# A change to a kernel

A Trainium2 kernel in raw Bass. Each change is traced through the code before it is run; then its result is given, and at the end why.

## The kernel

This version passes the check below.

~~~python
from contextlib import ExitStack
import math
import concourse.bass as bass
from concourse import mybir
F32 = mybir.dt.float32
BF16 = mybir.dt.bfloat16
I32 = mybir.dt.int32
ALU = mybir.AluOpType
ACT = mybir.ActivationFunctionType
AX = mybir.AxisListType.X
P = 128
TILES = 4
GE = TILES * P
WIN = 64
UNROLL = 4
LN2 = math.log(2.0)
EXP_MAX = 2.0 ** 60
CUTOFF = 10.0
EPS = 1e-5
LN_EXP_TABLE = 6
def positive(count):
    return not isinstance(count, int) or count > 0
def gnn_resnorm_kernel(nc, x, xT, attrT, src, dst, dst_groups, edge_weight,
                       aw_W, aw_b, m1_W, m1_b, m2_W, m2_b, o1_W, o1_b, o2_W, o2_b, out):
    N, F = out.shape
    NP = x.shape[0]
    NTILES = NP // P
    AR = attrT.shape[0]
    G = m1_W.shape[0]
    KF = F // P
    NT = src.shape[1]
    NG = NT // TILES
    NWIN = NP // WIN
    UNITS = (NTILES + 1) // 2
    CHUNKS = (NTILES + TILES - 1) // TILES
    assert KF == 2 and NG % UNROLL == 0 and N + WIN <= NP + WIN and NWIN * WIN == NP
    with ExitStack() as ctx:
        def sb(name, shape, dt=F32):
            return ctx.enter_context(nc.sbuf_tensor(name, shape, dt))
        def sem(name):
            return ctx.enter_context(nc.semaphore(name))
        psum = ctx.enter_context(nc.psum_tensor("psum", [P, 8, 512], F32))
        u1 = [psum[:, 2 * b:2 * b + 2, :] for b in range(2)]
        u2 = [psum[:, 4 + 2 * b:6 + 2 * b, :] for b in range(2)]
        win_sum = [psum[:, 2 * b, 0:KF * WIN].rearrange("p (k n) -> p k n", k=KF) for b in range(2)]
        lo_bc, hi_bc = psum[:, 2, 0:NG], psum[:, 3, 0:NG]
        h1_table = nc.dram_tensor("h1_table", (NP, F), F32, kind="Internal").ap()
        aw_sb = sb("aw_sb", [P, KF, F])
        m1_sb = sb("m1_sb", [P, F])
        m2_sb = sb("m2_sb", [P, KF, F])
        o1_sb = sb("o1_sb", [P, KF, F])
        o2_sb = sb("o2_sb", [P, KF, F])
        aw_bias = sb("aw_bias", [P, F])
        o2_bias = sb("o2_bias", [P, F])
        o1_bias = sb("o1_bias", [P, KF])
        o1_bias_ln2 = sb("o1_bias_ln2", [P, KF])
        m2_bias = sb("m2_bias", [P, F])
        m2_rest = sb("m2_rest", [P, 2, F])
        m2_part = sb("m2_part", [P, 3, F], BF16)
        m2_bias_rows = sb("m2_bias_rows", [P, 2, F], BF16)
        ones_bf = sb("ones_bf", [P, P], BF16)
        src_sb = sb("src_sb", [P, NT], I32)
        dst_sb = sb("dst_sb", [P, NT], I32)
        rel = sb("rel", [P, NT])
        cut = sb("cut", [P, NT])
        turns = sb("turns", [P, NT], I32)
        dst_g = sb("dst_g", [NG, GE], I32)
        ident = sb("ident", [P, P])
        iota_i = sb("iota_i", [P, WIN], I32)
        iota = sb("iota", [P, WIN])
        span_ends = sb("span_ends", [NG, 2])
        ends_wide = sb("ends_wide", [NG, 2, P])
        base = sb("base", [P, NG])
        span = sb("span", [P, NG])
        widest = sb("widest", [P, 1])
        base_i = sb("base_i", [P, NG], I32)
        widest_i = sb("widest_i", [P, 1], I32)
        rel_slow = sb("rel_slow", [P, TILES])
        att = sb("att", [P, 2, 2 * GE])
        e1 = sb("e1", [P, 2, KF * GE])
        a1 = sb("a1", [P, 2, KF * GE])
        e2 = sb("e2", [P, 2, TILES * F])
        msg = sb("msg", [P, 4, TILES * F])
        idx_now = sb("idx_now", [P, 4, TILES], I32)
        sel = sb("sel", [P, 2, TILES, WIN])
        agg = sb("agg", [P, KF, NP + WIN])
        xT_sb = sb("xT_sb", [P, KF, NP])
        h1_sb = sb("h1_sb", [P, NTILES, F])
        z = sb("z", [P, NTILES, F])
        stats = sb("stats", [P, NTILES, 6])
        mv = sb("mv", [P, NTILES, 2])
        var_eps = sb("var_eps", [P, NTILES])
        rstd0 = sb("rstd0", [P, NTILES])
        rstd = sb("rstd", [P, NTILES])
        newton = sb("newton", [P, NTILES])
        half_pi = sb("half_pi", [P, 1])
        half_one = sb("half_one", [P, 1])
        dst_loaded = sem("dst_loaded")
        edge_loaded = sem("edge_loaded")
        bias_loaded = sem("bias_loaded")
        m1_loaded = sem("m1_loaded")
        m2_loaded = sem("m2_loaded")
        aw_loaded = sem("aw_loaded")
        o_loaded = sem("o_loaded")
        XT_CUTS = [0, 768, 1536, 2304, NP]
        xT_loaded = [sem(f"xT_loaded{i}") for i in range(4)]
        x_loaded = sem("x_loaded")
        att_loaded = [sem(f"att_loaded{i}") for i in range(2)]
        consts_ready = sem("consts_ready")
        zeros_ready = sem("zeros_ready")
        setup_step = sem("setup_step")
        ends_ready = sem("ends_ready")
        ends_spread = sem("ends_spread")
        windows_ready = sem("windows_ready")
        m2_bias_ready = sem("m2_bias_ready")
        turns_ready = sem("turns_ready")
        sin_done = sem("sin_done")
        cut_ready = sem("cut_ready")
        h1_done = sem("h1_done")
        h1_ready = sem("h1_ready")
        h1_stored = sem("h1_stored")
        xb_ready = sem("xb_ready")
        m1_done = sem("m1_done")
        exp1_done = sem("exp1_done")
        clamp1_done = sem("clamp1_done")
        ln1_done = sem("ln1_done")
        a1_ready = sem("a1_ready")
        m2_done = sem("m2_done")
        exp2_done = sem("exp2_done")
        clamp2_done = sem("clamp2_done")
        ln2_done = sem("ln2_done")
        wf_ready = sem("wf_ready")
        idx_ready = sem("idx_ready")
        gathered = [sem(f"gathered{i}") for i in range(4)]
        msg_ready = sem("msg_ready")
        sel_ready = sem("sel_ready")
        win_done = sem("win_done")
        agg_added = sem("agg_added")
        slow_rel = sem("slow_rel")
        slow_sel = sem("slow_sel")
        slow_win = sem("slow_win")
        slow_added = sem("slow_added")
        o1_done = sem("o1_done")
        oexp_done = sem("oexp_done")
        oclamp_done = sem("oclamp_done")
        oln_done = sem("oln_done")
        t_ready = sem("t_ready")
        o2_done = sem("o2_done")
        out_step = sem("out_step")
        z_ready = sem("z_ready")
        var_ready = sem("var_ready")
        lnv_done = sem("lnv_done")
        rstd0_ready = sem("rstd0_ready")
        y_ready = sem("y_ready")
        stored = sem("stored")
        block = ctx.enter_context(nc.Block())
        def chunk_tiles(c):
            return min(TILES, NTILES - TILES * c)
        @block.sync
        def _(sp):
            sp.dma_start(dst_g[:, :], dst_groups).then_inc(dst_loaded, 16)
            sp.dma_start(aw_sb[:, :, :], aw_W.rearrange("(k p) f -> p k f", p=P)).then_inc(aw_loaded, 16)
            xT_v = xT.rearrange("(k p) n -> p k n", p=P)
            for i in range(4):
                a, b = XT_CUTS[i], XT_CUTS[i + 1]
                sp.dma_start(xT_sb[:, :, a:b], xT_v[:, :, a:b]).then_inc(xT_loaded[i], 16)
                if i == 0:
                    sp.dma_start(dst_sb[:, :], dst).then_inc(edge_loaded, 16)
                    sp.dma_start(cut[:, :], edge_weight).then_inc(edge_loaded, 16)
                    sp.dma_start(src_sb[:, :], src).then_inc(edge_loaded, 16)
                    sp.dma_start(aw_bias[:, :], aw_b.partition_broadcast(P)).then_inc(bias_loaded, 16)
                    sp.dma_start(m2_bias[:, :], m2_b.partition_broadcast(P)).then_inc(bias_loaded, 16)
                    sp.dma_start(o2_bias[:, :], o2_b.partition_broadcast(P)).then_inc(bias_loaded, 16)
                    sp.dma_start(o1_bias[:, :], o1_b).then_inc(bias_loaded, 16)
            sp.wait_ge(zeros_ready, 2)
            sp.dma_start(m1_sb[0:G, :], m1_W).then_inc(m1_loaded, 16)
            sp.dma_start(m1_sb[G:G + 1, :], m1_b.rearrange("(a f) -> a f", a=1)).then_inc(m1_loaded, 16)
            for c in range(2):
                sp.dma_start(att[0:AR, c, :], attrT[:, c * 2 * GE:(c + 1) * 2 * GE]).then_inc(att_loaded[c], 16)
            sp.dma_start(m2_sb[:, :, :], m2_W.rearrange("(k p) f -> p k f", p=P)).then_inc(m2_loaded, 16)
            for u in range(UNITS):
                n = min(2, NTILES - 2 * u)
                sp.wait_ge(h1_ready, u + 1)
                sp.dma_start(h1_table[u * 2 * P:(u * 2 + n) * P, :].rearrange("(t p) f -> p t f", p=P),
                             h1_sb[:, 2 * u:2 * u + n, :]).then_inc(h1_stored, 16)
            sp.dma_start(z[:, :, :], x.rearrange("(t p) f -> p t f", p=P)).then_inc(x_loaded, 16)
            sp.dma_start(o1_sb[:, :, :], o1_W.rearrange("(k p) f -> p k f", p=P)).then_inc(o_loaded, 16)
            sp.dma_start(o2_sb[:, :, :], o2_W.rearrange("(k p) f -> p k f", p=P)).then_inc(o_loaded, 16)
            with sp.Fori(1, NG // UNROLL) as q:
                for k in range(2):
                    sp.wait_ge(m1_done, q * 4 + (2 * k - 2))
                    sp.dma_start(att[0:AR, k, :], attrT[:, bass.ds((q * 2 + k) * 2 * GE, 2 * GE)])\
                      .then_inc(att_loaded[k], 16)
            for c in range(CHUNKS):
                sp.wait_ge(y_ready, c + 1)
                full = min(chunk_tiles(c), N // P - TILES * c)
                if full > 0:
                    sp.dma_start(out[c * GE:c * GE + full * P, :].rearrange("(t p) f -> p t f", p=P),
                                 z[:, TILES * c:TILES * c + full, :]).then_inc(stored, 16)
                if full < chunk_tiles(c):
                    sp.dma_start(out[N // P * P:N, :], z[0:N % P, N // P, :]).then_inc(stored, 16)
            stores = sum((min(chunk_tiles(c), N // P - TILES * c) > 0)
                         + (min(chunk_tiles(c), N // P - TILES * c) < chunk_tiles(c)) for c in range(CHUNKS))
            sp.wait_ge(stored, 16 * stores)
        @block.gpsimd
        def _(pool):
            pool.memset(ident[:, :], 0.0).then_inc(consts_ready, 1)
            pool.wait_ge(consts_ready, 1)
            pool.affine_select(out=ident[:, :], in_=ident[:, :], compare_op=ALU.not_equal, fill=1.0, base=0,
                               pattern=[[-1, P]], channel_multiplier=1).then_inc(consts_ready, 1)
            pool.iota(iota_i[:, :], [[1, WIN]], base=0, channel_multiplier=0).then_inc(consts_ready, 1)
            pool.wait_ge(edge_loaded, 48)
            def copy_indices(g, k):
                pool.tensor_copy(idx_now[:, k, :], src_sb[:, bass.ds(g * TILES, TILES)]).then_inc(idx_ready, 1)
            def gather(g, k, last=False):
                if positive(g - 3):
                    pool.wait_ge(win_done, g - 3)
                if positive(g - 2):
                    pool.wait_ge(msg_ready, g - 2)
                pool.wait_ge(idx_ready, g + 1)
                if not last:
                    copy_indices(g + 1, (k + 1) % 4)
                for j in range(TILES):
                    pool.indirect_dma_start(msg[:, k, j * F:(j + 1) * F], None, h1_table,
                                            bass.IndirectOffsetOnAxis(idx_now[:, k, j:j + 1], 0))\
                        .then_inc(gathered[k], 16)
            copy_indices(0, 0)
            pool.wait_ge(h1_stored, 16 * UNITS)
            for k in range(4):
                gather(k, k)
            with pool.Fori(1, NG // UNROLL - 1) as q:
                for k in range(4):
                    gather(q * UNROLL + k, k)
            for k in range(4):
                gather(NG - UNROLL + k, k, last=(k == 3))
            pool.wait_ge(x_loaded, 16)
            pool.wait_ge(bias_loaded, 64)
            for t in range(NTILES):
                last = pool.tensor_tensor(z[:, t, :], z[:, t, :], o2_bias[:, :], ALU.add)
            last.then_inc(xb_ready, 1)
        @block.scalar
        def _(act):
            act.wait_ge(turns_ready, 1)
            nc.scalar.activation(cut[:, :], cut[:, :], ACT.Abs).then_inc(sin_done, 1)
            act.wait_ge(sin_done, 1)
            nc.scalar.activation(cut[:, :], cut[:, :], ACT.Sin, bias=half_pi[:, 0:1],
                                 scale=-math.pi / (2 * CUTOFF)).then_inc(sin_done, 1)
            act.add_instruction(mybir.InstLoadActFuncSet(name=nc.get_next_instruction_name(),
                                                         act_func_set_id=LN_EXP_TABLE, ins=[], outs=[]))
            def exp1(g, k):
                b = k % 2
                act.wait_ge(m1_done, g + 1)
                if positive(g - 1):
                    act.wait_ge(a1_ready, g - 1)
                nc.scalar.activation(e1[:, b, :], u1[b], ACT.Exp).then_inc(exp1_done, 1)
            def ln1(g, k):
                b = k % 2
                act.wait_ge(clamp1_done, g + 1)
                nc.scalar.activation(e1[:, b, :], e1[:, b, :], ACT.Ln, bias=half_one[:, 0:1], scale=0.5)\
                  .then_inc(ln1_done, 1)
            def exp2(g, k):
                b = k % 2
                act.wait_ge(m2_done, g + 1)
                if positive(g - 1):
                    act.wait_ge(msg_ready, g - 1)
                nc.scalar.activation(e2[:, b, :], u2[b], ACT.Exp).then_inc(exp2_done, 1)
            def ln2(g, k):
                b = k % 2
                act.wait_ge(clamp2_done, g + 1)
                nc.scalar.activation(e2[:, b, :], e2[:, b, :], ACT.Ln, bias=half_one[:, 0:1], scale=0.5)\
                  .then_inc(ln2_done, 1)
            def step(s, k):
                edge = isinstance(s, int)
                if not edge or 0 <= s - 1 < NG:
                    exp2(s - 1, k - 1)
                if not edge or s + 1 < NG:
                    exp1(s + 1, k + 1)
                if not edge or 0 <= s - 1 < NG:
                    ln2(s - 1, k - 1)
                if not edge or s + 1 < NG:
                    ln1(s + 1, k + 1)
            exp1(0, 0)
            ln1(0, 0)
            for s in range(UNROLL):
                step(s, s)
            with act.Fori(1, NG // UNROLL - 1) as q:
                for k in range(UNROLL):
                    step(q * UNROLL + k, k)
            for s in range(NG - UNROLL, NG + 2):
                step(s, s)
            def o_exp(c):
                n = chunk_tiles(c) * P
                act.wait_ge(o1_done, c + 1)
                if c >= 2:
                    act.wait_ge(t_ready, c - 1)
                for h in range(KF):
                    last = nc.scalar.activation(e1[:, c % 2, h * GE:h * GE + n], u1[c % 2][:, h, 0:n], ACT.Exp,
                                                bias=o1_bias[:, h:h + 1])
                    if h == KF - 1:
                        last.then_inc(oexp_done, 1)
            def o_ln(c):
                n = chunk_tiles(c) * P
                act.wait_ge(oclamp_done, c + 1)
                ev = e1[:, c % 2, :].rearrange("p (h n) -> p h n", h=KF)[:, :, 0:n]
                nc.scalar.activation(ev, ev, ACT.Ln, bias=half_one[:, 0:1], scale=0.5).then_inc(oln_done, 1)
            def o_rstd(c):
                ts = slice(TILES * c, TILES * c + chunk_tiles(c))
                act.wait_ge(var_ready, c + 1)
                nc.scalar.activation(rstd0[:, ts], var_eps[:, ts], ACT.Ln).then_inc(lnv_done, 1)
                act.wait_ge(lnv_done, c + 1)
                nc.scalar.activation(rstd0[:, ts], rstd0[:, ts], ACT.Exp, scale=-0.5).then_inc(rstd0_ready, 1)
            act.wait_ge(bias_loaded, 64)
            for c in range(CHUNKS + 2):
                if c < CHUNKS:
                    o_exp(c)
                    o_ln(c)
                if c >= 2:
                    o_rstd(c - 2)
        @block.tensor
        def _(pe):
            pe.wait_ge(consts_ready, 2)
            pe.wait_ge(ends_ready, 1)
            for e, spread in enumerate((lo_bc, hi_bc)):
                last = nc.tensor.matmul(spread, ends_wide[:, e, :], ident[0:NG, 0:NG], start=True, stop=True)
            last.then_inc(ends_spread, 1)
            pe.wait_ge(aw_loaded, 16)
            for u in range(UNITS):
                n = min(2, NTILES - 2 * u)
                if u % 3 == 0 and u // 3 < 4:
                    pe.wait_ge(xT_loaded[u // 3], 16)
                if u >= 4:
                    pe.wait_ge(h1_ready, u - 3)
                bank = psum[:, 4 + u % 4, :]
                for j in range(n):
                    t = 2 * u + j
                    for kf in range(KF):
                        last = nc.tensor.matmul(bank[:, j * F:(j + 1) * F], xT_sb[:, kf, t * P:(t + 1) * P],
                                                aw_sb[:, kf, :], start=(kf == 0), stop=(kf == KF - 1))
                last.then_inc(h1_done, 1)
            def m1(g, k, c):
                b = k % 2
                pe.wait_ge(att_loaded[k // 2 % 2], 16 * (c + 1))
                if positive(g - 3):
                    pe.wait_ge(agg_added, g - 3)
                for h in range(KF):
                    last = nc.tensor.matmul(u1[b][:, h, :], m1_sb[:, h * P:(h + 1) * P],
                                            att[:, k // 2 % 2, k % 2 * GE:(k % 2 + 1) * GE], start=True, stop=True)
                last.then_inc(m1_done, 1)
            def m2(g, k):
                b = k % 2
                pe.wait_ge(a1_ready, g + 1)
                if positive(g - 1):
                    pe.wait_ge(wf_ready, g - 1)
                for h in range(2):
                    nc.tensor.matmul(u2[b][:, h, :], ones_bf[:, :], m2_bias_rows[:, :, :].rearrange("p a f -> p (a f)"),
                                     start=True, stop=False, skip_group_check=True)
                    for j in range(2):
                        for kf in range(KF):
                            e0 = kf * GE + (2 * h + j) * P
                            last = nc.tensor.matmul(u2[b][:, h, j * F:(j + 1) * F], a1[:, b, e0:e0 + P],
                                                    m2_sb[:, kf, :], start=False, stop=(kf == KF - 1),
                                                    skip_group_check=True)
                last.then_inc(m2_done, 1)
            def window(k, signal):
                for h in range(KF):
                    for j in range(TILES):
                        last = nc.tensor.matmul(win_sum[k % 2][:, h, :], msg[:, k, j * F + h * P:j * F + (h + 1) * P],
                                                sel[:, k % 2, j, :], start=(j == 0), stop=(j == TILES - 1))
                last.then_inc(signal, 1)
            def scatter(g, k, fits, last_group):
                def enter():
                    pe.wait_ge(msg_ready, g + 1)
                    if not last_group:
                        pe.wait_ge(a1_ready, g + 3)
                if not fits:
                    with pe.Fori(0, NWIN - 1) as w:
                        enter()
                        n = g * (NWIN - 1) + w
                        pe.wait_ge(slow_sel, n + 1)
                        pe.wait_ge(slow_added, n)
                        window(k, slow_win)
                    pe.wait_ge(slow_added, (g + 1) * (NWIN - 1))
                enter()
                pe.wait_ge(sel_ready, g + 1)
                window(k, win_done)
            def step(s, k, fits, q):
                edge = isinstance(s, int)
                if not edge or 0 <= s - 2 < NG:
                    scatter(s - 2, (k - 2) % UNROLL, fits, edge and s >= NG)
                if not edge or s < NG:
                    m2(s, k)
                if not edge or s + 2 < NG:
                    m1(s + 2, (k + 2) % UNROLL, q + (k + 2) // UNROLL)
            pe.wait_ge(m1_loaded, 32)
            pe.wait_ge(zeros_ready, 3)
            pe.wait_ge(windows_ready, 1)
            m1(0, 0, 0)
            m1(1, 1, 0)
            pe.wait_ge(m2_loaded, 16)
            pe.wait_ge(m2_bias_ready, 1)
            widest_span = pe.value_load(widest_i[0:1, 0:1], min_val=0, max_val=NP)
            def edges(fits):
                for s in range(UNROLL):
                    step(s, s, fits, 0)
                with pe.Fori(1, NG // UNROLL - 1) as q:
                    for k in range(UNROLL):
                        step(q * UNROLL + k, k, fits, q)
                for s in range(NG - UNROLL, NG + 2):
                    step(s, s % UNROLL, fits, s // UNROLL)
            with pe.If(widest_span < WIN):
                edges(True)
            with pe.Else():
                edges(False)
            def o1(c):
                n = chunk_tiles(c) * P
                if c >= 2:
                    pe.wait_ge(t_ready, c - 1)
                for h in range(KF):
                    for kf in range(KF):
                        last = nc.tensor.matmul(u1[c % 2][:, h, 0:n], o1_sb[:, kf, h * P:(h + 1) * P],
                                                agg[:, kf, c * GE:c * GE + n], start=(kf == 0), stop=(kf == KF - 1))
                last.then_inc(o1_done, 1)
            def o2(c):
                pe.wait_ge(t_ready, c + 1)
                if c >= 2:
                    pe.wait_ge(z_ready, c - 1)
                for j in range(chunk_tiles(c)):
                    for kf in range(KF):
                        e0 = kf * GE + j * P
                        last = nc.tensor.matmul(u2[c % 2][:, j // 2, j % 2 * F:(j % 2 + 1) * F], a1[:, c % 2, e0:e0 + P],
                                                o2_sb[:, kf, :], start=(kf == 0), stop=(kf == KF - 1))
                last.then_inc(o2_done, 1)
            pe.wait_ge(o_loaded, 32)
            pe.wait_ge(agg_added, NG)
            o1(0)
            for c in range(CHUNKS):
                if c + 1 < CHUNKS:
                    o1(c + 1)
                o2(c)
        @block.vector
        def _(dve):
            done = [0]
            def link(ins):
                done[0] += 1
                ins.then_inc(setup_step, 1)
                dve.wait_ge(setup_step, done[0])
            nc.vector.memset(m1_sb[:, :], 0.0).then_inc(zeros_ready, 1)
            nc.vector.memset(att[:, :, :], 0.0).then_inc(zeros_ready, 1)
            nc.vector.memset(half_pi[:, :], math.pi / 2)
            nc.vector.memset(half_one[:, :], 0.5)
            nc.vector.memset(ones_bf[:, :], 1.0)
            link(nc.vector.memset(ends_wide[:, :, :], 1.0))
            dve.wait_ge(dst_loaded, 16)
            nc.vector.tensor_reduce(span_ends[:, 0:1], dst_g[:, :], AX, ALU.min)
            link(nc.vector.tensor_reduce(span_ends[:, 1:2], dst_g[:, :], AX, ALU.max))
            for e in range(2):
                last = nc.vector.tensor_scalar(ends_wide[:, e, :], ends_wide[:, e, :], span_ends[:, e:e + 1], None, ALU.mult)
            last.then_inc(ends_ready, 1)
            dve.wait_ge(consts_ready, 3)
            nc.vector.tensor_copy(iota[:, :], iota_i[:, :])
            dve.wait_ge(edge_loaded, 48)
            link(nc.vector.tensor_scalar(turns[:, :], cut[:, :], 1.0 / (2 * CUTOFF), None, ALU.mult))
            nc.vector.scalar_tensor_tensor(out=cut[:, :], in0=turns[:, :], scalar=-2 * CUTOFF, in1=cut[:, :],
                                           op0=ALU.mult, op1=ALU.add).then_inc(turns_ready, 1)
            dve.wait_ge(ends_spread, 1)
            link(nc.vector.tensor_copy(base[:, :], lo_bc))
            link(nc.vector.tensor_tensor(span[:, :], hi_bc, base[:, :], ALU.subtract))
            link(nc.vector.tensor_reduce(widest[:, :], span[:, :], AX, ALU.max))
            nc.vector.tensor_copy(base_i[:, :], base[:, :])
            link(nc.vector.tensor_copy(widest_i[:, :], widest[:, :]))
            rel_v = rel[:, :].rearrange("p (g j) -> p g j", j=TILES)
            dst_v = dst_sb[:, :].rearrange("p (g j) -> p g j", j=TILES)
            for j in range(TILES):
                last = nc.vector.tensor_tensor(rel_v[:, :, j], dst_v[:, :, j], base[:, :], ALU.subtract)
            last.then_inc(windows_ready, 1)
            dve.wait_ge(bias_loaded, 64)
            for u in range(UNITS):
                n = min(2, NTILES - 2 * u)
                dve.wait_ge(h1_done, u + 1)
                nc.vector.tensor_tensor(h1_sb[:, 2 * u:2 * u + n, :],
                                        psum[:, 4 + u % 4, 0:n * F].rearrange("p (t f) -> p t f", t=n),
                                        aw_bias[:, :].unsqueeze(1).to_broadcast([P, n, F]), ALU.add).then_inc(h1_ready, 1)
            link(nc.vector.tensor_copy(m2_part[:, 0, :], m2_bias[:, :]))
            link(nc.vector.tensor_tensor(m2_rest[:, 0, :], m2_bias[:, :], m2_part[:, 0, :], ALU.subtract))
            link(nc.vector.tensor_copy(m2_part[:, 1, :], m2_rest[:, 0, :]))
            link(nc.vector.tensor_tensor(m2_rest[:, 1, :], m2_rest[:, 0, :], m2_part[:, 1, :], ALU.subtract))
            nc.vector.memset(m2_bias_rows[:, :, :], 0.0)
            link(nc.vector.tensor_copy(m2_part[:, 2, :], m2_rest[:, 1, :]))
            for i in range(3):
                for twice in range(2):
                    last = nc.vector.tensor_copy(m2_bias_rows[32 * i:32 * i + 1, twice, :], m2_part[32 * i:32 * i + 1, i, :])
            last.then_inc(m2_bias_ready, 1)
            dve.wait_ge(sin_done, 2)
            nc.vector.tensor_tensor(cut[:, :], cut[:, :], cut[:, :], ALU.mult).then_inc(cut_ready, 1)
            nc.vector.tensor_scalar(o1_bias_ln2[:, :], o1_bias[:, :], -LN2, None, ALU.add)
            nc.vector.memset(agg[:, :, :], 0.0).then_inc(zeros_ready, 1)
            def clamp1(g, k):
                b = k % 2
                dve.wait_ge(exp1_done, g + 1)
                nc.vector.tensor_scalar(e1[:, b, :], e1[:, b, :], EXP_MAX, None, ALU.min).then_inc(clamp1_done, 1)
            def act1(g, k):
                b = k % 2
                dve.wait_ge(ln1_done, g + 1)
                if positive(g - 1):
                    dve.wait_ge(m2_done, g - 1)
                nc.vector.scalar_tensor_tensor(out=a1[:, b, :].rearrange("p (h e) -> p h e", h=KF), in0=u1[b],
                                               scalar=-LN2, in1=e1[:, b, :].rearrange("p (h e) -> p h e", h=KF),
                                               op0=ALU.add, op1=ALU.max).then_inc(a1_ready, 1)
            def clamp2(g, k):
                b = k % 2
                dve.wait_ge(exp2_done, g + 1)
                nc.vector.tensor_scalar(e2[:, b, :], e2[:, b, :], EXP_MAX, None, ALU.min).then_inc(clamp2_done, 1)
            def filt(g, k):
                b = k % 2
                dve.wait_ge(ln2_done, g + 1)
                ev = e2[:, b, :].rearrange("p (h e) -> p h e", h=2)
                nc.vector.scalar_tensor_tensor(out=ev, in0=u2[b], scalar=-LN2, in1=ev,
                                               op0=ALU.add, op1=ALU.max).then_inc(wf_ready, 1)
            def message(g, k, rounds):
                dve.wait_ge(gathered[k], rounds * (16 * TILES) + 16 * TILES)
                dve.wait_ge(wf_ready, g + 1)
                nc.vector.tensor_tensor(msg[:, k, :], msg[:, k, :], e2[:, k % 2, :], ALU.mult).then_inc(msg_ready, 1)
            def select(g, k, rels, signal):
                for j in range(TILES):
                    last = nc.vector.tensor_scalar(sel[:, k % 2, j, :], iota[:, :], rels(j),
                                                   cut[:, bass.ds(g * TILES + j, 1)], ALU.is_equal, ALU.mult)
                last.then_inc(signal, 1)
            def add_window(k, start, signal):
                nc.vector.tensor_tensor(agg[:, :, bass.ds(start, WIN)], agg[:, :, bass.ds(start, WIN)],
                                        win_sum[k % 2], ALU.add).then_inc(signal, 1)
            def select_own(g, k):
                if positive(g - 1):
                    dve.wait_ge(win_done, g - 1)
                select(g, k, lambda j: rel[:, bass.ds(g * TILES + j, 1)], sel_ready)
            def add_own(g, k):
                start = dve.value_load(base_i[0:1, bass.ds(g, 1)], min_val=0, max_val=N)
                dve.wait_ge(win_done, g + 1)
                if positive(g):
                    dve.wait_ge(agg_added, g)
                add_window(k, start, agg_added)
            def add_all(g, k):
                nc.vector.tensor_copy(rel_slow[:, :], dst_sb[:, bass.ds(g * TILES, TILES)]).then_inc(slow_rel, 1)
                with dve.Fori(0, NWIN - 1) as w:
                    n = g * (NWIN - 1) + w
                    dve.wait_ge(slow_rel, g * NWIN + w + 1)
                    select(g, k, lambda j: rel_slow[:, j:j + 1], slow_sel)
                    nc.vector.tensor_scalar(rel_slow[:, :], rel_slow[:, :], -float(WIN), None, ALU.add)\
                      .then_inc(slow_rel, 1)
                    dve.wait_ge(slow_win, n + 1)
                    dve.wait_ge(slow_added, n)
                    add_window(k, w * WIN, slow_added)
                dve.wait_ge(slow_rel, g * NWIN + NWIN)
                select(g, k, lambda j: rel_slow[:, j:j + 1], sel_ready)
                dve.wait_ge(win_done, g + 1)
                dve.wait_ge(slow_added, (g + 1) * (NWIN - 1))
                add_window(k, NP - WIN, agg_added)
            def step(s, k, fits, q):
                edge = isinstance(s, int)
                mid = not edge or 0 <= s - 1 < NG
                if mid:
                    clamp2(s - 1, k - 1)
                if not edge or s + 1 < NG:
                    clamp1(s + 1, k + 1)
                if mid and fits:
                    select_own(s - 1, (k - 1) % UNROLL)
                if mid:
                    filt(s - 1, k - 1)
                if not edge or s + 1 < NG:
                    act1(s + 1, k + 1)
                if mid:
                    message(s - 1, (k - 1) % UNROLL, q + (k - 1) // UNROLL)
                if not edge or 0 <= s - 2 < NG:
                    (add_own if fits else add_all)(s - 2, (k - 2) % UNROLL)
            dve.wait_ge(cut_ready, 1)
            dve.wait_ge(zeros_ready, 3)
            dve.wait_ge(windows_ready, 1)
            clamp1(0, 0)
            act1(0, 0)
            widest_span = dve.value_load(widest_i[0:1, 0:1], min_val=0, max_val=NP)
            def edges(fits):
                for s in range(UNROLL):
                    step(s, s, fits, 0)
                with dve.Fori(1, NG // UNROLL - 1) as q:
                    for k in range(UNROLL):
                        step(q * UNROLL + k, k, fits, q)
                for s in range(NG - UNROLL, NG + 2):
                    step(s, s % UNROLL, fits, s // UNROLL)
            with dve.If(widest_span < WIN):
                edges(True)
            with dve.Else():
                edges(False)
            steps = [0]
            def then(ins):
                steps[0] += 1
                ins.then_inc(out_step, 1)
                dve.wait_ge(out_step, steps[0])
            def o_act(c):
                n = chunk_tiles(c) * P
                dve.wait_ge(oexp_done, c + 1)
                ev = e1[:, c % 2, :].rearrange("p (h n) -> p h n", h=KF)[:, :, 0:n]
                nc.vector.tensor_scalar(ev, ev, EXP_MAX, None, ALU.min).then_inc(oclamp_done, 1)
                dve.wait_ge(oln_done, c + 1)
                if c >= 2:
                    dve.wait_ge(o2_done, c - 1)
                for h in range(KF):
                    last = nc.vector.scalar_tensor_tensor(
                        out=a1[:, c % 2, h * GE:h * GE + n], in0=u1[c % 2][:, h, 0:n], scalar=o1_bias_ln2[:, h:h + 1],
                        in1=e1[:, c % 2, h * GE:h * GE + n], op0=ALU.add, op1=ALU.max)
                last.then_inc(t_ready, 1)
            def o_sum(c):
                n = chunk_tiles(c)
                ts = slice(TILES * c, TILES * c + n)
                dve.wait_ge(o2_done, c + 1)
                nc.vector.tensor_tensor(z[:, ts, :].rearrange("p t f -> p (t f)"),
                                        u2[c % 2].rearrange("p a f -> p (a f)")[:, 0:n * F],
                                        z[:, ts, :].rearrange("p t f -> p (t f)"), ALU.add).then_inc(z_ready, 1)
                dve.wait_ge(z_ready, c + 1)
                for t in range(TILES * c, TILES * c + n):
                    last = nc.vector.bn_stats(stats[:, t, :], z[:, t, :])
                then(last)
                for t in range(TILES * c, TILES * c + n):
                    last = nc.vector.bn_aggr(mv[:, t, :], stats[:, t, :])
                then(last)
                nc.vector.tensor_scalar(var_eps[:, ts], mv[:, ts, 1], EPS, None, ALU.add).then_inc(var_ready, 1)
            def o_norm(c):
                n = chunk_tiles(c)
                ts = slice(TILES * c, TILES * c + n)
                dve.wait_ge(rstd0_ready, c + 1)
                then(nc.vector.tensor_tensor(newton[:, ts], rstd0[:, ts], rstd0[:, ts], ALU.mult))
                then(nc.vector.tensor_tensor(newton[:, ts], newton[:, ts], var_eps[:, ts], ALU.mult))
                then(nc.vector.tensor_scalar(newton[:, ts], newton[:, ts], -0.5, 1.5, ALU.mult, ALU.add))
                then(nc.vector.tensor_tensor(rstd[:, ts], newton[:, ts], rstd0[:, ts], ALU.mult))
                for t in range(TILES * c, TILES * c + n):
                    last = nc.vector.tensor_scalar(z[:, t, :], z[:, t, :], mv[:, t, 0:1], rstd[:, t:t + 1],
                                                   ALU.subtract, ALU.mult)
                last.then_inc(y_ready, 1)
            dve.wait_ge(xb_ready, 1)
            for c in range(CHUNKS + 2):
                if c < CHUNKS:
                    o_act(c)
                if 1 <= c <= CHUNKS:
                    o_sum(c - 1)
                if c >= 2:
                    o_norm(c - 2)
_WEIGHTS = ['aw_W', 'aw_b', 'm1_W', 'm1_b', 'm2_W', 'm2_b', 'o1_W', 'o1_b', 'o2_W', 'o2_b']
def kernel(**inputs):
    import numpy as np
    import concourse.bacc as bacc
    from concourse import mybir as mb
    from concourse.bass_utils import run_bass_kernel_spmd
    x = np.asarray(inputs["x"])
    n, f = x.shape
    edges = inputs["src"].shape[0]
    attrs = inputs["edge_attr_50"].shape[1]
    nodes_pad = -(-n // P) * P
    edges_pad = -(-edges // (GE * UNROLL)) * GE * UNROLL
    rows = -(-(attrs + 1) // 16) * 16
    more = edges_pad - edges
    def by_tile(a, fill):
        a = np.pad(np.asarray(a), (0, more), constant_values=fill)
        return np.ascontiguousarray(a.reshape(-1, P).T)
    x_pad = np.pad(x, ((0, nodes_pad - n), (0, 0)))
    attr = np.zeros((rows, edges_pad), x.dtype)
    attr[:attrs, :edges] = np.asarray(inputs["edge_attr_50"]).T
    attr[attrs] = 1
    arrays = {
        "x": x_pad,
        "xT": np.ascontiguousarray(x_pad.T),
        "attrT": attr,
        "src": by_tile(inputs["src"], 0),
        "dst": by_tile(inputs["dst"], n),
        "dst_groups": np.pad(np.asarray(inputs["dst"]), (0, more), constant_values=n).reshape(-1, GE),
        "edge_weight": by_tile(inputs["edge_weight"], 0),
    }
    for w in _WEIGHTS:
        arrays[w] = np.ascontiguousarray(inputs["L0_gnn_" + w])
    arrays["o1_b"] = np.ascontiguousarray(arrays["o1_b"].reshape(-1, P).T)
    nc = bacc.Bacc("TRN2", target_bir_lowering=False, num_devices=1)
    args = {k: nc.dram_tensor(f"in_{k}", a.shape, mb.dt.from_np(a.dtype), kind="ExternalInput").ap()
            for k, a in arrays.items()}
    out = nc.dram_tensor("out_0", (n, f), mb.dt.float32, kind="ExternalOutput").ap()
    gnn_resnorm_kernel(nc, **args, out=out)
    r = run_bass_kernel_spmd(nc, [{f"in_{k}": a for k, a in arrays.items()}], core_ids=[0])
    return r.results[0]["out_0"]
~~~

## The check

Each version is built for the chip and then run in the instruction-level simulator with its race detector on. The run must end, and the outputs must be finite and agree with the reference within bounds. A version can fail by a data race, a semaphore race, a deadlock, NaN or inf, wrong values, a read of memory that it has not written, or a refusal by the build. The simulator fills memory that was never written with NaN and refuses most reads of bytes that still belong to an earlier tile. The race detector takes semaphore waits and drains, with what follows from them, as order. Queue order serves between TensorE's matmuls and transposes, except in the row-tile case below; on another engine it does not order a compute instruction's write after an earlier compute instruction's read, whatever the distance. It also counts as data races, when nothing orders them, two engines on one PSUM bank and 32-partition quadrant, reads included; two matmuls from different row tiles of one tiling mode into one bank and quadrant; and two Pool instructions in which different Q7 cores both read or both write the same 16 partitions, the cores being counted from each operand's start partition. A wait on an engine's compute instruction covers its earlier compute instructions. Most reads of SBUF or PSUM bytes last written under another tensor's name are refused, padding included.

## Change 1, to the kernel above

~~~diff
--- before.py
+++ after.py
@@ -5,6 +5,7 @@
 F32 = mybir.dt.float32
 BF16 = mybir.dt.bfloat16
 I32 = mybir.dt.int32
+F32R = mybir.dt.float32r
 ALU = mybir.AluOpType
 ACT = mybir.ActivationFunctionType
 AX = mybir.AxisListType.X
@@ -47,6 +48,7 @@
         h1_table = nc.dram_tensor("h1_table", (NP, F), F32, kind="Internal").ap()
         aw_sb = sb("aw_sb", [P, KF, F])
         m1_sb = sb("m1_sb", [P, F])
+        m1_part = sb("m1_part", [P, 2, F], F32R)
         m2_sb = sb("m2_sb", [P, KF, F])
         o1_sb = sb("o1_sb", [P, KF, F])
         o2_sb = sb("o2_sb", [P, KF, F])
@@ -77,6 +79,7 @@
         widest_i = sb("widest_i", [P, 1], I32)
         rel_slow = sb("rel_slow", [P, TILES])
         att = sb("att", [P, 2, 2 * GE])
+        att_part = sb("att_part", [P, 2, 2 * GE], F32R)
         e1 = sb("e1", [P, 2, KF * GE])
         a1 = sb("a1", [P, 2, KF * GE])
         e2 = sb("e2", [P, 2, TILES * F])
@@ -112,6 +115,7 @@
         ends_ready = sem("ends_ready")
         ends_spread = sem("ends_spread")
         windows_ready = sem("windows_ready")
+        m1_ready = sem("m1_ready")
         m2_bias_ready = sem("m2_bias_ready")
         turns_ready = sem("turns_ready")
         sin_done = sem("sin_done")
@@ -120,6 +124,8 @@
         h1_ready = sem("h1_ready")
         h1_stored = sem("h1_stored")
         xb_ready = sem("xb_ready")
+        att_rounded = sem("att_rounded")
+        att_ready = sem("att_ready")
         m1_done = sem("m1_done")
         exp1_done = sem("exp1_done")
         clamp1_done = sem("clamp1_done")
@@ -172,11 +178,14 @@
                     sp.dma_start(m2_bias[:, :], m2_b.partition_broadcast(P)).then_inc(bias_loaded, 16)
                     sp.dma_start(o2_bias[:, :], o2_b.partition_broadcast(P)).then_inc(bias_loaded, 16)
                     sp.dma_start(o1_bias[:, :], o1_b).then_inc(bias_loaded, 16)
-            sp.wait_ge(zeros_ready, 2)
-            sp.dma_start(m1_sb[0:G, :], m1_W).then_inc(m1_loaded, 16)
-            sp.dma_start(m1_sb[G:G + 1, :], m1_b.rearrange("(a f) -> a f", a=1)).then_inc(m1_loaded, 16)
             for c in range(2):
-                sp.dma_start(att[0:AR, c, :], attrT[:, c * 2 * GE:(c + 1) * 2 * GE]).then_inc(att_loaded[c], 16)
+                for r in range(2):
+                    sp.dma_start(att[r * AR:(r + 1) * AR, c, :], attrT[:, c * 2 * GE:(c + 1) * 2 * GE])\
+                      .then_inc(att_loaded[c], 16)
+            sp.wait_ge(zeros_ready, 1)
+            for r in (0, AR):
+                sp.dma_start(m1_sb[r:r + G, :], m1_W).then_inc(m1_loaded, 16)
+                sp.dma_start(m1_sb[r + G:r + G + 1, :], m1_b.rearrange("(a f) -> a f", a=1)).then_inc(m1_loaded, 16)
             sp.dma_start(m2_sb[:, :, :], m2_W.rearrange("(k p) f -> p k f", p=P)).then_inc(m2_loaded, 16)
             for u in range(UNITS):
                 n = min(2, NTILES - 2 * u)
@@ -188,9 +197,10 @@
             sp.dma_start(o2_sb[:, :, :], o2_W.rearrange("(k p) f -> p k f", p=P)).then_inc(o_loaded, 16)
             with sp.Fori(1, NG // UNROLL) as q:
                 for k in range(2):
-                    sp.wait_ge(m1_done, q * 4 + (2 * k - 2))
-                    sp.dma_start(att[0:AR, k, :], attrT[:, bass.ds((q * 2 + k) * 2 * GE, 2 * GE)])\
-                      .then_inc(att_loaded[k], 16)
+                    sp.wait_ge(att_ready, q * 2 + (k - 1))
+                    for r in range(2):
+                        sp.dma_start(att[r * AR:(r + 1) * AR, k, :], attrT[:, bass.ds((q * 2 + k) * 2 * GE, 2 * GE)])\
+                          .then_inc(att_loaded[k], 16)
             for c in range(CHUNKS):
                 sp.wait_ge(y_ready, c + 1)
                 full = min(chunk_tiles(c), N // P - TILES * c)
@@ -224,15 +234,27 @@
                     pool.indirect_dma_start(msg[:, k, j * F:(j + 1) * F], None, h1_table,
                                             bass.IndirectOffsetOnAxis(idx_now[:, k, j:j + 1], 0))\
                         .then_inc(gathered[k], 16)
+            def low_parts(c, slot):
+                low = slice(AR, 2 * AR)
+                pool.wait_ge(att_rounded, c + 1)
+                pool.tensor_tensor(att_part[low, slot, :], att[low, slot, :], att_part[low, slot, :].bitcast(F32),
+                                   ALU.subtract).then_inc(att_ready, 1)
+            low_parts(0, 0)
+            low_parts(1, 1)
             copy_indices(0, 0)
             pool.wait_ge(h1_stored, 16 * UNITS)
             for k in range(4):
                 gather(k, k)
+            low_parts(2, 0)
             with pool.Fori(1, NG // UNROLL - 1) as q:
                 for k in range(4):
                     gather(q * UNROLL + k, k)
+                    if k % 2:
+                        low_parts(q * 2 + (k + 1) // 2, (k + 1) // 2 % 2)
             for k in range(4):
                 gather(NG - UNROLL + k, k, last=(k == 3))
+                if k == 1:
+                    low_parts(NG // 2 - 1, 1)
             pool.wait_ge(x_loaded, 16)
             pool.wait_ge(bias_loaded, 64)
             for t in range(NTILES):
@@ -247,6 +269,11 @@
                                  scale=-math.pi / (2 * CUTOFF)).then_inc(sin_done, 1)
             act.add_instruction(mybir.InstLoadActFuncSet(name=nc.get_next_instruction_name(),
                                                          act_func_set_id=LN_EXP_TABLE, ins=[], outs=[]))
+            def round_attributes(c, slot, rounds):
+                act.wait_ge(att_loaded[slot], 32 * rounds + 32)
+                if positive(c - 1):
+                    act.wait_ge(m1_done, c * 2 - 2)
+                nc.scalar.activation(att_part[:, slot, :], att[:, slot, :], ACT.Copy).then_inc(att_rounded, 1)
             def exp1(g, k):
                 b = k % 2
                 act.wait_ge(m1_done, g + 1)
@@ -269,7 +296,7 @@
                 act.wait_ge(clamp2_done, g + 1)
                 nc.scalar.activation(e2[:, b, :], e2[:, b, :], ACT.Ln, bias=half_one[:, 0:1], scale=0.5)\
                   .then_inc(ln2_done, 1)
-            def step(s, k):
+            def step(s, k, q):
                 edge = isinstance(s, int)
                 if not edge or 0 <= s - 1 < NG:
                     exp2(s - 1, k - 1)
@@ -279,15 +306,19 @@
                     ln2(s - 1, k - 1)
                 if not edge or s + 1 < NG:
                     ln1(s + 1, k + 1)
+                if k % 2 == 0 and (not edge or s + 4 < NG):
+                    round_attributes(q * 2 + 2 + k // 2, k // 2, q + 1)
+            for c in range(2):
+                round_attributes(c, c, 0)
             exp1(0, 0)
             ln1(0, 0)
             for s in range(UNROLL):
-                step(s, s)
+                step(s, s, 0)
             with act.Fori(1, NG // UNROLL - 1) as q:
                 for k in range(UNROLL):
-                    step(q * UNROLL + k, k)
+                    step(q * UNROLL + k, k, q)
             for s in range(NG - UNROLL, NG + 2):
-                step(s, s)
+                step(s, s % UNROLL, s // UNROLL)
             def o_exp(c):
                 n = chunk_tiles(c) * P
                 act.wait_ge(o1_done, c + 1)
@@ -339,12 +370,14 @@
                 last.then_inc(h1_done, 1)
             def m1(g, k, c):
                 b = k % 2
-                pe.wait_ge(att_loaded[k // 2 % 2], 16 * (c + 1))
+                pe.wait_ge(att_ready, c * 2 + k // 2 + 1)
                 if positive(g - 3):
                     pe.wait_ge(agg_added, g - 3)
                 for h in range(KF):
-                    last = nc.tensor.matmul(u1[b][:, h, :], m1_sb[:, h * P:(h + 1) * P],
-                                            att[:, k // 2 % 2, k % 2 * GE:(k % 2 + 1) * GE], start=True, stop=True)
+                    for part in range(2):
+                        last = nc.tensor.matmul(u1[b][:, h, :], m1_part[:, part, h * P:(h + 1) * P],
+                                                att_part[:, k // 2, k % 2 * GE:(k % 2 + 1) * GE],
+                                                start=(part == 0), stop=(part == 1))
                 last.then_inc(m1_done, 1)
             def m2(g, k):
                 b = k % 2
@@ -377,9 +410,9 @@
                         enter()
                         n = g * (NWIN - 1) + w
                         pe.wait_ge(slow_sel, n + 1)
-                        pe.wait_ge(slow_added, n)
+                        pe.wait_ge(slow_added, n + 1)
                         window(k, slow_win)
-                    pe.wait_ge(slow_added, (g + 1) * (NWIN - 1))
+                    pe.wait_ge(slow_added, (g + 1) * (NWIN - 1) + 1)
                 enter()
                 pe.wait_ge(sel_ready, g + 1)
                 window(k, win_done)
@@ -391,8 +424,8 @@
                     m2(s, k)
                 if not edge or s + 2 < NG:
                     m1(s + 2, (k + 2) % UNROLL, q + (k + 2) // UNROLL)
-            pe.wait_ge(m1_loaded, 32)
-            pe.wait_ge(zeros_ready, 3)
+            pe.wait_ge(m1_ready, 1)
+            pe.wait_ge(zeros_ready, 2)
             pe.wait_ge(windows_ready, 1)
             m1(0, 0, 0)
             m1(1, 1, 0)
@@ -445,7 +478,6 @@
                 ins.then_inc(setup_step, 1)
                 dve.wait_ge(setup_step, done[0])
             nc.vector.memset(m1_sb[:, :], 0.0).then_inc(zeros_ready, 1)
-            nc.vector.memset(att[:, :, :], 0.0).then_inc(zeros_ready, 1)
             nc.vector.memset(half_pi[:, :], math.pi / 2)
             nc.vector.memset(half_one[:, :], 0.5)
             nc.vector.memset(ones_bf[:, :], 1.0)
@@ -480,6 +512,10 @@
                 nc.vector.tensor_tensor(h1_sb[:, 2 * u:2 * u + n, :],
                                         psum[:, 4 + u % 4, 0:n * F].rearrange("p (t f) -> p t f", t=n),
                                         aw_bias[:, :].unsqueeze(1).to_broadcast([P, n, F]), ALU.add).then_inc(h1_ready, 1)
+            dve.wait_ge(m1_loaded, 64)
+            link(nc.vector.tensor_copy(m1_part[:, 0, :], m1_sb[:, :]))
+            nc.vector.tensor_tensor(m1_part[:, 1, :], m1_sb[:, :], m1_part[:, 0, :].bitcast(F32), ALU.subtract)\
+              .then_inc(m1_ready, 1)
             link(nc.vector.tensor_copy(m2_part[:, 0, :], m2_bias[:, :]))
             link(nc.vector.tensor_tensor(m2_rest[:, 0, :], m2_bias[:, :], m2_part[:, 0, :], ALU.subtract))
             link(nc.vector.tensor_copy(m2_part[:, 1, :], m2_rest[:, 0, :]))
@@ -493,7 +529,8 @@
             dve.wait_ge(sin_done, 2)
             nc.vector.tensor_tensor(cut[:, :], cut[:, :], cut[:, :], ALU.mult).then_inc(cut_ready, 1)
             nc.vector.tensor_scalar(o1_bias_ln2[:, :], o1_bias[:, :], -LN2, None, ALU.add)
-            nc.vector.memset(agg[:, :, :], 0.0).then_inc(zeros_ready, 1)
+            nc.vector.memset(agg[:, 0, :], 0.0).then_inc(slow_added, 1)
+            nc.vector.memset(agg[:, 1, :], 0.0).then_inc(zeros_ready, 1)
             def clamp1(g, k):
                 b = k % 2
                 dve.wait_ge(exp1_done, g + 1)
@@ -519,60 +556,71 @@
             def message(g, k, rounds):
                 dve.wait_ge(gathered[k], rounds * (16 * TILES) + 16 * TILES)
                 dve.wait_ge(wf_ready, g + 1)
-                nc.vector.tensor_tensor(msg[:, k, :], msg[:, k, :], e2[:, k % 2, :], ALU.mult).then_inc(msg_ready, 1)
-            def select(g, k, rels, signal):
                 for j in range(TILES):
-                    last = nc.vector.tensor_scalar(sel[:, k % 2, j, :], iota[:, :], rels(j),
-                                                   cut[:, bass.ds(g * TILES + j, 1)], ALU.is_equal, ALU.mult)
-                last.then_inc(signal, 1)
+                    row = msg[:, k, j * F:(j + 1) * F]
+                    last = nc.vector.scalar_tensor_tensor(
+                        out=row, in0=e2[:, k % 2, j * F:(j + 1) * F], scalar=cut[:, bass.ds(g * TILES + j, 1)],
+                        in1=row, op0=ALU.mult, op1=ALU.mult)
+                last.then_inc(msg_ready, 1)
+            def select(k, rels, signal):
+                nc.vector.tensor_tensor(sel[:, k % 2, :, :], iota[:, :].unsqueeze(1).to_broadcast([P, TILES, WIN]),
+                                        rels.unsqueeze(2).to_broadcast([P, TILES, WIN]), ALU.is_equal)\
+                  .then_inc(signal, 1)
             def add_window(k, start, signal):
                 nc.vector.tensor_tensor(agg[:, :, bass.ds(start, WIN)], agg[:, :, bass.ds(start, WIN)],
                                         win_sum[k % 2], ALU.add).then_inc(signal, 1)
             def select_own(g, k):
                 if positive(g - 1):
                     dve.wait_ge(win_done, g - 1)
-                select(g, k, lambda j: rel[:, bass.ds(g * TILES + j, 1)], sel_ready)
-            def add_own(g, k):
-                start = dve.value_load(base_i[0:1, bass.ds(g, 1)], min_val=0, max_val=N)
+                select(k, rel[:, bass.ds(g * TILES, TILES)], sel_ready)
+            def add_own(g, k, start):
                 dve.wait_ge(win_done, g + 1)
                 if positive(g):
                     dve.wait_ge(agg_added, g)
                 add_window(k, start, agg_added)
             def add_all(g, k):
+                if positive(g):
+                    dve.wait_ge(sel_ready, g)
                 nc.vector.tensor_copy(rel_slow[:, :], dst_sb[:, bass.ds(g * TILES, TILES)]).then_inc(slow_rel, 1)
                 with dve.Fori(0, NWIN - 1) as w:
                     n = g * (NWIN - 1) + w
                     dve.wait_ge(slow_rel, g * NWIN + w + 1)
-                    select(g, k, lambda j: rel_slow[:, j:j + 1], slow_sel)
+                    select(k, rel_slow[:, :], slow_sel)
+                    dve.wait_ge(slow_sel, n + 1)
                     nc.vector.tensor_scalar(rel_slow[:, :], rel_slow[:, :], -float(WIN), None, ALU.add)\
                       .then_inc(slow_rel, 1)
                     dve.wait_ge(slow_win, n + 1)
-                    dve.wait_ge(slow_added, n)
+                    dve.wait_ge(slow_added, n + 1)
                     add_window(k, w * WIN, slow_added)
                 dve.wait_ge(slow_rel, g * NWIN + NWIN)
-                select(g, k, lambda j: rel_slow[:, j:j + 1], sel_ready)
+                select(k, rel_slow[:, :], sel_ready)
                 dve.wait_ge(win_done, g + 1)
-                dve.wait_ge(slow_added, (g + 1) * (NWIN - 1))
+                dve.wait_ge(slow_added, (g + 1) * (NWIN - 1) + 1)
                 add_window(k, NP - WIN, agg_added)
             def step(s, k, fits, q):
                 edge = isinstance(s, int)
                 mid = not edge or 0 <= s - 1 < NG
+                end = not edge or 0 <= s - 2 < NG
+                if end and fits:
+                    start = dve.value_load(base_i[0:1, bass.ds(s - 2, 1)], min_val=0, max_val=N)
                 if mid:
                     clamp2(s - 1, k - 1)
+                if mid and fits:
+                    select_own(s - 1, (k - 1) % UNROLL)
                 if not edge or s + 1 < NG:
                     clamp1(s + 1, k + 1)
-                if mid and fits:
-                    select_own(s - 1, (k - 1) % UNROLL)
+                if end and fits:
+                    add_own(s - 2, (k - 2) % UNROLL, start)
                 if mid:
                     filt(s - 1, k - 1)
                 if not edge or s + 1 < NG:
                     act1(s + 1, k + 1)
                 if mid:
                     message(s - 1, (k - 1) % UNROLL, q + (k - 1) // UNROLL)
-                if not edge or 0 <= s - 2 < NG:
-                    (add_own if fits else add_all)(s - 2, (k - 2) % UNROLL)
+                if end and not fits:
+                    add_all(s - 2, (k - 2) % UNROLL)
             dve.wait_ge(cut_ready, 1)
-            dve.wait_ge(zeros_ready, 3)
+            dve.wait_ge(zeros_ready, 2)
             dve.wait_ge(windows_ready, 1)
             clamp1(0, 0)
             act1(0, 0)
@@ -654,7 +702,7 @@
     attrs = inputs["edge_attr_50"].shape[1]
     nodes_pad = -(-n // P) * P
     edges_pad = -(-edges // (GE * UNROLL)) * GE * UNROLL
-    rows = -(-(attrs + 1) // 16) * 16
+    rows = P // 2
     more = edges_pad - edges
     def by_tile(a, fill):
         a = np.pad(np.asarray(a), (0, more), constant_values=fill)
~~~

### Trace

1. Hunks in order.
- `F32R` is added; new tensors `m1_part` [P,2,F] and `att_part` [P,2,2·GE], both F32R; new semaphores `m1_ready`, `att_rounded`, `att_ready`.
- Sync: each `att` slot is loaded twice (partitions 0:AR, AR:2AR), 32 on `att_loaded` per round. `m1_sb` is loaded twice after `zeros_ready` 1. The loop reload waits on `att_ready`.
- Pool: `low_parts` writes `att_part[64:128]`.
- Scalar: `round_attributes` copies `att` to `att_part`; `step` gains `q`.
- Tensor: `m1` accumulates two parts; `slow_added` counts rise by 1; `zeros_ready` 3 becomes 2.
- Vector: the `att` memset goes; `m1_part` is built; the `agg` memset is split; `cut` moves to `message`; `select` becomes one op; `add_own` moves earlier; `add_all` gains waits.
- Host: `rows = P // 2`, so AR = 64.

2. Coverage and arithmetic. Two loads fill all 128 partitions of `att`, so the removed memset leaves nothing unwritten. `attr[attrs] = 1` sits at row 50. `m1_sb` holds rows 0..50 and 64..114, the rest zero. `m1_part` covers 128 partitions. Partitions 0:64 of `att_part` hold the rounded value and 64:128 the remainder, so both parts sum to (W_hi+W_lo)·(a_hi+a_lo), the full product. `ln2` and the other scalar steps use `k % 2`, unchanged by `s % UNROLL`.

3. `zeros_ready` now has two increments, the `m1_sb` memset and the `agg[:, 1, :]` memset. Sync waits 1, PE and DVE wait 2. The second covers the `agg[:, 0, :]` memset, being later on the same engine. That memset gives `slow_added` its extra 1, matching every `n + 1`.

4. `m1_part` setup. DVE waits `m1_loaded` 64 (four DMAs) after the h1 loop. Sync issues those loads before it waits on `h1_ready`. The copy is linked, and PE waits `m1_ready` 1. No cycle forms here.

5. Attribute chunks c = 0..NG/2−1, slot c%2. Sync at (q,k) loads chunk c = 2q+k after `att_ready >= c−1`, meaning `low_parts(c−2)` finished; that op waited `att_rounded >= c−1`, so both readers of the slot are done. Scalar waits `att_loaded[slot] >= 32*rounds+32` with rounds = q+1 for c = 2q+2+k//2; chunk 2 needs 64, its second round. Could a later load fill the count? Chunk c+2 issues only after `att_ready >= c+1`, which follows this wait. `m1_done >= 2c−2` frees the slot from groups 2c−4 and 2c−3. Pool order: 0, 1, 2, then q=1 gives 3 and 4, the last q gives NG/2−3 and NG/2−2, the tail NG/2−1. Scalar's tail has s+4 < NG false, and its last loop trip gives NG/2−1. PE waits `att_ready >= chunk+1`.

6. Can the new chain deadlock? Scalar step s (even) rounds chunk c = s/2+2 and needs `m1_done >= s+2`, which is m1(s+1); `exp1(s+1)` in the same step already waited for it. Pool `low_parts(2)` follows `gather(3,3)`, needing `msg_ready >= 1` (DVE step 1). PE m1(4) in step 2 needs `att_ready >= 3`. message(0) needs m2(0) and `act1(2)` needs m1(2), both PE step 0, so it resolves. `low_parts(3)` follows gather(5): `win_done >= 2`, `msg_ready >= 3`. scatter(1) is PE step 3, needing `a1_ready >= 4`; message(2) is DVE step 3, after `act1(4)`. m1(6), needing chunk 3, is PE step 4. Scalar's round(3) in step 2 needs chunk 3 loaded, which needs `att_ready >= 2` and sync past the h1 stores. Round(4) in step 4 needs `att_ready >= 3`. Round(5) in step 6 needs `low_parts(3)`, already free. Every link points backward.

7. PSUM banks 0 and 2 hold both `win_sum` and `u1`. `add_own(s−2)` now runs mid step s. scatter(s−2) waits `msg_ready >= s−1` and `a1_ready >= s+1`, both DVE step s−1, so window(g) follows act1(g+2), the last reader of `u1[g%2]` (exp1 precedes it through ln1). m1(g+4) waits `agg_added >= g+1`. During `add_own(g)` on bank 2b, Scalar's exp1(s+1) reads the other parity; exp1(s+2) waits for m1(s+2), itself behind `agg_added`. In the tail, g = NG−2 and NG−1 skip the `a1_ready` wait; `msg_ready >= NG−1` is step NG−1, after act1(NG−1) in step NG−2, and the window for NG−1 follows `add_own(NG−3)` in step NG−1. Could `add_own` stall DVE in a cycle? PE step s−1 ends in m1(s+1), needing `agg_added >= s−2` from DVE step s−1; it is met.

8. `sel`: `select_own(g)` waits `win_done >= g−1`, freeing slot g%2. In `add_all`, `slow_sel >= n+1` orders the `rel_slow` update after the read, and `sel_ready >= g` does the same for the copy. `message` reads `e2` after `wf_ready`; `exp2` rewrites after `msg_ready >= g−1`, raised by the last of four ops.

9. Pool `low_parts` operands: output and both inputs start at partition 64 with 64 partitions, all SBUF. The detector counts cores from each operand's start partition, so core 0 reads `att[64:80]` and `att_part[64:80]` and writes `att_part[64:80]`. Neighbours include `copy_indices`, where core 4 reads `src_sb[64:80]` and core 4 writes `idx_now[64:80]`. The check's rule names "different Q7 cores both read or both write the same 16 partitions". Read as the same bytes, these tensors are disjoint, and successive `low_parts` use identical cores. Read as partitions alone, `low_parts(1, 1)` followed directly by `copy_indices(0, 0)` has no wait between them: `low_parts(1,1)` raises `att_ready`, which Pool never waits on. The check frames races as accesses to the same memory, which favours the first reading; the Trainium skill ("GPSIMD Engine Reference") states core k owns partitions 16k..16k+15 and warns only about data one core wrote and another reads. Scalar's write of `att_part` precedes through `att_rounded`. The next Scalar overwrite follows `m1_done`, hence `att_ready`. The gather's read of `idx_now` is untouched.

10. Legality. Both matmul operands are float32r, K=128, N=512 into one bank, and each is produced by a compute engine writing F32R; the Trainium skill does not say whether Pool may write float32r or how `bitcast(F32)` reads are treated. The `scalar_tensor_tensor` in `message` has all SBUF inputs at partition 0. `cut[:, bass.ds(...)]` is a register-offset pointer scalar, four-byte aligned. SBUF grows by 2 KiB plus 8 KiB per partition. With NP near 3072: `agg` 25, `xT_sb`, `h1_sb`, `z` 24 each, `msg` 16, five 8 KiB buffers, weights and biases about 20 KiB; roughly 175 KiB plus the NT arrays, whose size is not given.

11. Registers: `start` is loaded earlier in the step and used once within it; `base_i` is covered by `windows_ready`.

12. Weighing. No count disagrees and no cycle appears. The riskiest new access is Pool's in-place update of `att_part[low, slot, :]`, closed by `pool.wait_ge(att_rounded, c + 1)` before it and `act.wait_ge(m1_done, c * 2 - 2)` after it. Residual risks are the Q7-core rule at partition 64 and a build refusal over float32r on Pool. The version is expected to pass.

Verdict before the run: it passes the check (chance of passing: 66 in 100).

### Result

The version failed with a data race.

~~~text
RaceCondition: Serialization hazard (Pool instruction with Q7 core 0 reading SBUF partitions 64-79 then Pool instruction with Q7 core 4 reading SBUF partitions 64-79): the earlier instruction is Pool instruction #10 and engine Pool is only synchronized with Pool instructions through #8 when the current instruction issues; two Q7 cores both reading, or both writing, the same 16 SBUF partitions at the same time can corrupt data and hang the Pool engine (seen on trn2 hardware). Make the Pool engine wait for the earlier instruction's completion before it issues the current one.
Earlier instruction:
I-162 :  PL TensorTensor wait:S[att_rounded]>=2 out=[dt.float32r@att_part_set+132096:[[2048, 64], [1, 1024]]] in=[dt.float32@att_set+132096:[[2048, 64], [1, 1024]], dt.float32@att_part_set+132096:[[2048, 64], [1, 1024]]] op=AluOpType.subtract  update:S[att_ready]++1
Current instruction:
I-163 :  PL TensorCopy out=[dt.int32@idx_now_set:[[16, 128], [1, 4]]] in=[dt.int32@src_sb_set:[[416, 128], [1, 4]]]  update:S[idx_ready]++1
~~~

## Trying a fix

Step 9 names this pair under its rejected reading: `low_parts(1, 1)` is #10, `copy_indices(0, 0)` the current instruction, Pool synchronized through #8. `low = slice(AR, 2 * AR)` sets it off. Starting at partition 0 gives every such pair matching cores; waits would be needed at each neighbouring call.

~~~diff
--- before.py
+++ after.py
@@ -236,5 +236,5 @@
                         .then_inc(gathered[k], 16)
             def low_parts(c, slot):
-                low = slice(AR, 2 * AR)
+                low = slice(0, AR)
                 pool.wait_ge(att_rounded, c + 1)
                 pool.tensor_tensor(att_part[low, slot, :], att[low, slot, :], att_part[low, slot, :].bitcast(F32),
~~~

Cores 0 to 3 now serve partitions 0 to 63 in `low_parts`, as in every 128-partition Pool operation. Both halves of `att` and `m1_sb` hold equal rows, so exchanging remainder and rounded halves keeps the product. No wait, count or space changes. Remaining risks are a fault later in the run, in the moved `add_own` or the float32r matmuls, which this early stop could have hidden; the recounted waits make that less likely. Chance of passing: 85 in 100.

The patched version passed the check.

The run confirms that starting `low_parts` at partition 0 ends the hazard. It cures the fault: the same line serves all `low_parts` calls, so the later ones beside `copy_indices` need no mending. No wait is added, and no overlap or part of the change is given up. The other hunks passed only together, and the patched version was not run on a chip.

## Why change 1 failed

The rule is in the check's text: two Pool instructions in which different Q7 cores both read, or both write, the same 16 partitions count as a race when nothing orders them, with cores counted from each operand's start partition. The tensors need not match. Before the change every Pool compute operand started at partition 0, so a core kept the same 16 partitions throughout. The message reports corruption and hangs seen on trn2.

The trace in hindsight. Step 9 found the pair and the missing wait, then dismissed it: "The check frames races as accesses to the same memory, which favours the first reading". It assumed that the rule needs the same bytes. Its support from a fixed map, core k owning partitions 16k..16k+15, fails for an operand that starts at partition 64, where the cores are counted from 64. The check's text lists this case under "It also counts as data races" and says "the same 16 partitions", naming no tensor. A rule that covers two reads cannot be about data dependence. Step 12 kept the case as a "residual" risk and called the in-place update of `att_part` the riskiest access, though its two waits order it. The other residual risk, float32r written by Pool, stands in the patched version, which was built and passed.

To carry over. When a change adds a Pool compute instruction whose operands start at a partition other than 0, map cores from each operand's start partition and compare with the Pool instructions that no wait orders against it. Different cores reading, or writing, the same 16 partitions need a wait or an explicit drain that covers the earlier instruction even when the tensors differ, unless the operands can be moved so that the cores match.
